# A change to a kernel

A Trainium2 kernel in raw Bass. Each change is traced through the code before it is run; then its result is given, and at the end why.

## The inputs

The reference program's inputs, by name, type and shape:

~~~text
L0_attn_x: float32 [1, 4096, 256]
L0_attn_Wq: float32 [256, 256]
L0_attn_bq: float32 [256]
L0_attn_Wk: float32 [256, 256]
L0_attn_bk: float32 [256]
L0_attn_Wv: float32 [256, 256]
L0_attn_bv: float32 [256]
L0_attn_Wo: float32 [256, 256]
L0_attn_bo: float32 [256]
L0_ffn_w1_w: float32 [1024, 256]
L0_ffn_w1_s: float32 [1024]
L0_ffn_w2_w: float32 [1024, 256]
L0_ffn_w2_s: float32 [1024]
L0_ffn_h1_w: float32 [1024, 1024]
L0_ffn_h1_s: float32 [1024]
L0_ffn_h2_w: float32 [1024, 1024]
L0_ffn_h2_s: float32 [1024]
L0_ffn_w3_w: float32 [256, 1024]
L0_ffn_w3_s: float32 [256]
~~~

## The kernel

This version passes the check below. Parts that the changes do not touch are left out, as marked.

~~~python
import concourse.bass as bass
from concourse import mybir
from contextlib import ExitStack
import numpy as np
F32 = mybir.dt.float32
F32R = mybir.dt.float32r
BF16 = mybir.dt.bfloat16
ACT = mybir.ActivationFunctionType
ALU = mybir.AluOpType
AX = mybir.AxisListType
P = 128
T = 4096
D = 256
DH = D // P
HEADS = 16
HD = D // HEADS
CH = 512
NCH = T // CH
TPC = CH // P
NT = T // P
QUAD = 4
NQUAD = HEADS // QUAD
F = 1024
FK = F // P
VW = HD + 1
VROW = HEADS * VW + (32 - VW)
PARTS = 3
TERMS = [(0, 0), (0, 1), (1, 0), (1, 1), (0, 2), (2, 0)]
SROWS = HD * len(TERMS)
TURN = -1
TURN_LAG = 4
SLACK = 28 * CH
FIRST_EARLY = 3
FIRST_AHEAD = 4
RING_R = 4
RING_K = 3
RING_P = 4
MASKED = -1e30
EPS = 1e-5
def project(nc, block, keep, io, qp_d, kp_d, v_d, front):
    PAIRS = 2
    NU = PAIRS * NCH
    BUFS = 3
    SLOTS = 3
    with ExitStack() as ctx:
        def sb(name, shape, dt=F32):
            return ctx.enter_context(nc.sbuf_tensor("pr_" + name, shape, dt))
        def sem(name):
            return keep.enter_context(nc.semaphore("pr_" + name))
        w = [sb(f"w{a}", [P, DH, D]) for a in "qkv"]
        bias = sb("bias", [P, 2 * PAIRS])
        xt = sb("xt", [P, BUFS, DH, CH])
        cos = sb("cos", [P, BUFS, CH])
        sin = sb("sin", [P, BUFS, CH])
        lin = sb("lin", [P, 2, 2, CH])
        t1 = sb("t1", [P, 2, 2, CH])
        t2 = sb("t2", [P, 2, CH])
        full = sb("full", [P, 2, 2, CH])
        rest = sb("rest", [P, 2, 2, CH])
        parts = sb("parts", [P, SLOTS, PARTS, 2, CH], BF16)
        vals = sb("vals", [P, 2, 2, HEADS, VW])
        main_ps = [ctx.enter_context(nc.psum_tensor(f"pr_main{i}", [P, CH], F32)) for i in range(4)]
        v_ps = [ctx.enter_context(nc.psum_tensor(f"pr_v{i}", [P, 2, D], F32)) for i in range(2)]
        w_loaded = [sem(f"w{a}_loaded") for a in "qkv"]
        bias_loaded = sem("bias_loaded")
        x_loaded = [sem(f"x_loaded{u}") for u in range(BUFS)]
        cos_loaded = [sem(f"cos_loaded{u}") for u in range(BUFS)]
        sin_loaded = [sem(f"sin_loaded{u}") for u in range(BUFS)]
        v_ones = sem("v_ones")
        main_ready = sem("main_ready")
        lin_ready = sem("lin_ready")
        t1_ready = sem("t1_ready")
        t2_ready = sem("t2_ready")
        full_ready = sem("full_ready")
        hi_ready = sem("hi_ready")
        rest_ready = sem("rest_ready")
        mid_ready = sem("mid_ready")
        parts_ready = sem("parts_ready")
        parts_stored = [sem(f"parts_stored{s}") for s in range(SLOTS)]
        v_ready = sem("v_ready")
        v_taken = sem("v_taken")
        v_stored = [sem(f"v_stored{s}") for s in range(2)]
        def load_weight(queue, i, name):
            queue.dma_start(w[i][:, :, :], io[name].rearrange("(c p) o -> p c o", p=P)).then_inc(w_loaded[i], 16)
        def load(queue, n):
            u = n % BUFS
            queue.dma_start(xt[:, u, :, :], io["xT"][n]).then_inc(x_loaded[u], 16)
            queue.dma_start(cos[:, u, :], io["cos"][n]).then_inc(cos_loaded[u], 16)
            queue.dma_start(sin[:, u, :], io["sin"][n]).then_inc(sin_loaded[u], 16)
        @block.tensor
        def _(pe):
            def main(g):
                n, m = divmod(g, PAIRS)
                if m == 0:
                    pe.wait_ge(x_loaded[n % BUFS], 16 * (n // BUFS + 1))
                if n == 0:
                    pe.wait_ge(w_loaded[m], 16)
                for half in range(2):
                    if g >= 2:
                        pe.wait_ge(lin_ready, 2 * (g - 2) + half + 1)
                        pe.wait_ge(t2_ready, 2 * (g - 2) + half + 1)
                    bank = main_ps[2 * (g % 2) + half]
                    for c in range(DH):
                        last = nc.tensor.matmul(bank[:, :], w[m][:, c, half * P:(half + 1) * P], xt[:, n % BUFS, c, :],
                                                start=(c == 0), stop=(c == DH - 1))
                    last.then_inc(main_ready, 1)
            def values(n, i):
                if n == 0 and i == 0:
                    pe.wait_ge(w_loaded[2], 16)
                if n > 0:
                    pe.wait_ge(v_taken, 2 * (n - 1) + i + 1)
                for j in range(2):
                    tile = slice((2 * i + j) * P, (2 * i + j + 1) * P)
                    for c in range(DH):
                        last = nc.tensor.matmul(v_ps[i][:, j, :], xt[:, n % BUFS, c, tile], w[2][:, c, :],
                                                start=(c == 0), stop=(c == DH - 1))
                last.then_inc(v_ready, 1)
            for g in range(NU):
                main(g)
                values(*divmod(g, PAIRS))
        @block.scalar
        def _(act):
            def linear(g):
                m = g % PAIRS
                for half in range(2):
                    act.wait_ge(main_ready, 2 * g + half + 1)
                    if g >= 2:
                        act.wait_ge(t1_ready, 2 * (g - 2) + half + 1)
                    nc.scalar.activation(lin[:, g % 2, half, :], main_ps[2 * (g % 2) + half][:, :], ACT.Identity,
                                         bias=bias[:, 2 * m + half:2 * m + half + 1]).then_inc(lin_ready, 1)
            def take_values(n, i):
                if n == 0:
                    act.wait_ge(v_ones, 1)
                else:
                    act.wait_ge(v_stored[i], 32 * n)
                act.wait_ge(v_ready, 2 * n + i + 1)
                nc.scalar.activation(vals[:, i, :, :, 0:HD], v_ps[i][:, :, :].rearrange("p j (h d) -> p j h d", d=HD), ACT.Copy
                                     ).then_inc(v_taken, 1)
            load_weight(act, 0, "WqT")
            act.dma_start(bias[:, :], io["bias"]).then_inc(bias_loaded, 16)
            act.dma_start(cos[:, 0, :], io["cos"][0]).then_inc(cos_loaded[0], 16)
            act.dma_start(sin[:, 0, :], io["sin"][0]).then_inc(sin_loaded[0], 16)
            for n in range(1, BUFS):
                load(act, n)
            act.wait_ge(bias_loaded, 16)
            linear(0)
            for g in range(NU + 1):
                if g + 1 < NU:
                    linear(g + 1)
                if g < NU:
                    take_values(*divmod(g, PAIRS))
                    act.wait_ge(full_ready, 2 * g + 2)
                    if g >= SLOTS:
                        act.wait_ge(parts_stored[g % SLOTS], 16 * 2 * (g // SLOTS))
                    nc.scalar.activation(parts[:, g % SLOTS, 0, :, :], full[:, g % 2, :, :], ACT.Copy).then_inc(hi_ready, 1)
                if g >= 1:
                    act.wait_ge(rest_ready, g)
                    nc.scalar.activation(parts[:, (g - 1) % SLOTS, 1, :, :], rest[:, (g - 1) % 2, :, :], ACT.Copy
                                         ).then_inc(mid_ready, 1)
                n, m = divmod(g, PAIRS)
                if m == 1 and 1 <= n and n - 1 + BUFS < NCH:
                    act.wait_ge(v_ready, 2 * n)
                    act.wait_ge(t1_ready, 2 * PAIRS * n)
                    act.wait_ge(t2_ready, 2 * PAIRS * n)
                    load(act, n - 1 + BUFS)
        @block.gpsimd
        def _(pool):
            nc.gpsimd.memset(vals[:, :, :, :, :], 1.0).then_inc(v_ones, 1)
            nc.gpsimd.memset(front.vq[:, NT * QUAD * VW:], 0.0).then_inc(front.pad_ready, 1)
            for g in range(NU):
                n, m = divmod(g, PAIRS)
                if m == 0:
                    pool.wait_ge(cos_loaded[n % BUFS], 16 * (n // BUFS + 1))
                for half in range(2):
                    pool.wait_ge(lin_ready, 2 * g + half + 1)
                    if g >= 2:
                        pool.wait_ge(full_ready, 2 * (g - 2) + half + 1)
                    nc.gpsimd.tensor_tensor(t1[:, g % 2, half, :], lin[:, g % 2, half, :], cos[:, n % BUFS, :], ALU.mult
                                            ).then_inc(t1_ready, 1)
        @block.vector
        def _(dve):
            dve.wait_ge(bias_loaded, 16)
            for g in range(NU + 2):
                n, m = divmod(g, PAIRS)
                if g < NU:
                    if m == 0:
                        dve.wait_ge(sin_loaded[n % BUFS], 16 * (n // BUFS + 1))
                    for half in range(2):
                        dve.wait_ge(lin_ready, 2 * g + half + 1)
                        if g >= 1:
                            dve.wait_ge(full_ready, 2 * (g - 1) + 2 - half)
                        nc.vector.scalar_tensor_tensor(out=t2[:, half, :], in0=main_ps[2 * (g % 2) + half][:, :],
                                                       scalar=bias[:, 2 * m + half:2 * m + half + 1], in1=sin[:, n % BUFS, :],
                                                       op0=ALU.add, op1=ALU.mult).then_inc(t2_ready, 1)
                if 1 <= g <= NU:
                    dve.wait_ge(hi_ready, g)
                    if g >= 3:
                        dve.wait_ge(parts_ready, g - 2)
                    nc.vector.tensor_tensor(rest[:, (g - 1) % 2, :, :], full[:, (g - 1) % 2, :, :], parts[:, (g - 1) % SLOTS, 0, :, :],
                                            ALU.subtract).then_inc(rest_ready, 1)
                if g < NU:
                    dve.wait_ge(t2_ready, 2 * g + 2)
                    for half, op in enumerate((ALU.subtract, ALU.add)):
                        dve.wait_ge(t1_ready, 2 * g + half + 1)
                        nc.vector.tensor_tensor(full[:, g % 2, half, :], t1[:, g % 2, half, :], t2[:, 1 - half, :], op
                                                ).then_inc(full_ready, 1)
                if 2 <= g:
                    dve.wait_ge(mid_ready, g - 1)
                    nc.vector.tensor_tensor(parts[:, (g - 2) % SLOTS, 2, :, :], rest[:, (g - 2) % 2, :, :],
                                            parts[:, (g - 2) % SLOTS, 1, :, :], ALU.subtract).then_inc(parts_ready, 1)
        @block.sync
        def _(sp):
            sp.dma_start(xt[:, 0, :, :], io["xT"][0]).then_inc(x_loaded[0], 16)
            load_weight(sp, 2, "WvT")
            load_weight(sp, 1, "WkT")
            for dst, src in ((front.ident32, "ident"), (front.mask32, "mask"), (front.causal, "causal")):
                sp.dma_start(dst[:, :], io[src]).then_inc(front.consts_loaded, 16)
            sp.dma_start(front.kst[SROWS:SROWS + PARTS, :, :].rearrange("p h t -> p (h t)").bitcast(F32), io["ones"]).then_inc(front.ones_loaded, 16)
            for g in range(NU):
                n, m = divmod(g, PAIRS)
                early = n - 2
                if 0 <= early < FIRST_EARLY:
                    if m == 0:
                        for slot in range(SLOTS):
                            sp.wait_ge(parts_stored[slot], 16 * 2 * len(range(slot, PAIRS * (early + 1), SLOTS)))
                    front.load_first(sp, qp_d, kp_d, early, range(m, len(TERMS), PAIRS))
                sp.wait_ge(parts_ready, g + 1)
                for half in range(2):
                    sp.dma_start((qp_d, kp_d)[m].rearrange("a (p f) n t -> f p a n t", f=2)[half, :, :, n, :],
                                 parts[:, g % SLOTS, :, half, :]).then_inc(parts_stored[g % SLOTS], 16)
                sp.wait_ge(v_taken, g + 1)
                for j in range(2):
                    sp.dma_start(v_d[:, :, n, 2 * m + j, :].rearrange("q p e -> p q e"),
                                 vals[:, m, j, :, :].rearrange("p (q h) e -> p q (h e)", q=NQUAD)
                                 ).then_inc(v_stored[m], 16)
            for s in range(SLOTS):
                sp.wait_ge(parts_stored[s], 16 * 2 * len(range(s, NU, SLOTS)))
            for i in range(2):
                sp.wait_ge(v_stored[i], 32 * NCH)
    return dict(lin_ready=(lin_ready, 2 * NU), t2_ready=(t2_ready, 2 * NU), v_taken=(v_taken, 2 * NCH),
                v_stored0=(v_stored[0], 32 * NCH), v_stored1=(v_stored[1], 32 * NCH))
def attend_plan():
    blocks = []
    for quad in range(NQUAD):
        blocks += [(quad, c) for c in (range(NCH) if quad % 2 == 0 else reversed(range(NCH)))]
    units = [(n, i, h, s) for n, (_, c) in enumerate(blocks) for i in range(TPC) for h in range(QUAD) for s in range(c + 1)]
    groups = [(n, j) for n, (_, c) in enumerate(blocks) for j in range(TPC * (c + 1))]
    last_unit = {x[0]: k for k, x in enumerate(units)}
    turn_after = {min(k + TURN_LAG, len(units) - 1): n for n, k in last_unit.items()}
    rows = []
    for k, x in enumerate(units):
        rows.append(x)
        if k in turn_after:
            rows.append((turn_after[k], TURN, 0, 0))
    return blocks, rows, groups
def row_width(c, i, s):
    return CH if s < c else (i + 1) * P
def key_start(c, j):
    return max(0, j * P - c * CH)
def rows_before_keys(blocks, rows, groups):
    turn_at = {n: r for r, (n, i, _, _) in enumerate(rows) if i == TURN}
    size = [QUAD * TPC * (c * CH + (TPC + 1) * P // 2) for _, c in blocks]
    total = sum(size)
    before, r, row_cols, key_cols, start = [], 0, 0, 0, 0
    for n, j in groups:
        c = blocks[n][1]
        for h in range(QUAD):
            if (j, h) == (0, 0):
                start = key_cols
            rise = size[n + 1] if n + 1 < NQUAD * NCH else 0
            lead = size[n] + (key_cols - start) * (rise - size[n]) // size[n]
            if blocks[n][0] not in (0, NQUAD - 1):
                lead = max(size)
            goal = min(total, key_cols + lead + SLACK)
            while r < len(rows) and (row_cols < goal or rows[r][1] == TURN):
                m, i, _, s = rows[r]
                row_cols += 0 if i == TURN else row_width(blocks[m][1], i, s)
                r += 1
            assert r > turn_at[n]
            before.append(r)
            key_cols += CH - key_start(c, j)
    assert r == len(rows)
    return before
def attend(nc, block, keep, io, qp_d, kp_d, v_d, max_d, o_d, front, prep, projected):
    blocks, rows, groups = attend_plan()
    before = rows_before_keys(blocks, rows, groups)
    NB = len(blocks)
    NG = len(groups)
    last_row = {n: r for r, (n, i, _, _) in enumerate(rows) if i != TURN}
    turn_at = {n: r for r, (n, i, _, _) in enumerate(rows) if i == TURN}
    last_group = {n: g for g, (n, _) in enumerate(groups)}
    out_after = {min(g + 1, NG - 1): n for n, g in last_group.items()}
    diagonal_at = [r for r, (n, i, _, s) in enumerate(rows) if i != TURN and s == blocks[n][1]]
    diagonal = {r: k for k, r in enumerate(diagonal_at)}
    MR = PARTS * QUAD * TPC
    PREP_QUAD = NQUAD - 1
    prep_block = blocks.index((PREP_QUAD, NCH - 1))
    rows_done = min(g for g in range(NG) if before[QUAD * g + QUAD - 1] == len(rows))
    with ExitStack() as ctx:
        def sb(name, shape, dt=F32):
            return ctx.enter_context(nc.sbuf_tensor("at_" + name, shape, dt))
        def sem(name):
            return keep.enter_context(nc.semaphore("at_" + name))
        qst = [front.qst, sb("q_stack1", [P, NCH, QUAD, CH], BF16)]
        kst = [front.kst, sb("k_stack1", [P, QUAD, T], BF16)]
        vq = [front.vq, sb("values1", [P, NT * QUAD * VW + 32 - VW])]
        probs = sb("probs", [P, RING_P, QUAD, CH])
        outs = sb("outs", [P, 2, CH])
        ident32, mask32, masked = front.ident32, front.mask32, front.masked
        ident = sb("ident", [P, P], BF16)
        mask = sb("mask", [P, P], BF16)
        causal = front.causal
        segmax = sb("segmax", [P, 2, QUAD * TPC, NCH])
        negmax = sb("negmax", [P, QUAD * TPC])
        maxrest = sb("maxrest", [P, QUAD * TPC])
        maxparts = sb("maxparts", [P, 2, PARTS, QUAD * TPC], BF16)
        maxrows = sb("maxrows", [MR, 2, P], BF16)
        row_ps = [ctx.enter_context(nc.psum_tensor(f"at_row{i}", [P, CH], F32)) for i in range(RING_R)]
        key_ps = [ctx.enter_context(nc.psum_tensor(f"at_key{i}", [P, CH], F32)) for i in range(RING_K)]
        o_ps = ctx.enter_context(nc.psum_tensor("at_o", [P, CH], F32))
        consts_ready = sem("consts_ready")
        pad_ready = sem("pad_ready")
        ones_loaded = [front.ones_loaded, sem("ones_loaded1")]
        first_loaded = front.first_loaded
        stacks_loaded = [sem(f"stacks_loaded{q}") for q in range(NQUAD)]
        values_loaded = [sem(f"values_loaded{q}") for q in range(NQUAD)]
        rows_ready = sem("rows_ready")
        rows_taken = sem("rows_taken")
        split = sem("split")
        maxparts_ready = sem("maxparts_ready")
        max_spilled = sem("max_spilled")
        max_stored = [sem(f"max_stored{i}") for i in range(4)]
        keys_ready = sem("keys_ready")
        probs_ready = sem("probs_ready")
        probs_used = sem("probs_used")
        out_taken = sem("out_taken")
        out_stored = [sem(f"out_stored{i}") for i in range(2)]
        @block.gpsimd
        def _(pool):
            def load(u, quad):
                q_v = qp_d.rearrange("a (q h d) n t -> a q d h n t", q=NQUAD, d=HD)
                k_v = kp_d.rearrange("a (q h d) n t -> a q d h (n t)", q=NQUAD, d=HD)
                start = 6 if quad == 1 else last_group[(quad - 1) * NCH - 1] + 1
                for r, (qa, ka) in enumerate(TERMS):
                    part = slice(r * HD, (r + 1) * HD)
                    for h in range(QUAD):
                        pool.wait_ge(probs_used, start + 7 * (QUAD * r + h) // 2)
                        pool.dma_start(qst[u][part, :, h, :], q_v[qa, quad, :, h]).then_inc(stacks_loaded[quad], 16)
                        pool.dma_start(kst[u][part, h, :], k_v[ka, quad, :, h]).then_inc(stacks_loaded[quad], 16)
            def load_values(u, quad):
                pool.dma_start(vq[u][:, 0:NT * QUAD * VW], v_d[quad].rearrange("p n i e -> p (n i e)")
                               ).then_inc(values_loaded[quad], 16)
            for i in range(2):
                pool.wait_ge(*projected[f"v_stored{i}"])
            load_values(0, 0)
            nc.gpsimd.memset(vq[1][:, NT * QUAD * VW:], 0.0).then_inc(pad_ready, 1)
            for quad in range(1, NQUAD):
                load(quad % 2, quad)
                load_values(quad % 2, quad)
            pool.wait_ge(probs_used, last_group[PREP_QUAD * NCH - 1] + 1)
            prep.fill(pool)
            prep.inverse_root(pool, 0)
        @block.sync
        def _(sp):
            def store_max(n):
                u, c = blocks[n][0] % 2, blocks[n][1]
                sp.wait_ge(rows_taken, turn_at[n] + 1)
                sp.dma_start(max_d[n].rearrange("a (r x) -> (a r) x", x=P), maxrows[:, n % 2, :]).then_inc(max_spilled, 16)
                sp.wait_ge(max_spilled, 16 * (n + 1))
                if n >= 4:
                    sp.wait_ge(max_stored[n % 4], 16 * (n // 4))
                sp.dma_start(qst[u][SROWS:SROWS + PARTS, c, :, :].rearrange("a h t -> a (h t)"), max_d[n]
                             ).then_inc(max_stored[n % 4], 16)
            def store_out(n):
                quad, c = blocks[n]
                sp.wait_ge(out_taken, n + 1)
                for h in range(QUAD):
                    sp.dma_start(o_d[c, :, quad * QUAD + h, :], outs[32 * h:32 * h + VW, n % 2, :]).then_inc(out_stored[n % 2], 16)
            sp.dma_start(kst[1][SROWS:SROWS + PARTS, :, :].rearrange("p h t -> p (h t)").bitcast(F32), io["ones"]).then_inc(ones_loaded[1], 16)
            for c in range(FIRST_EARLY, FIRST_AHEAD):
                front.load_first(sp, qp_d, kp_d, c)
            done = 0
            for g in range(NG):
                for h in range(QUAD):
                    for r in range(done, before[QUAD * g + h]):
                        n, i, _, _ = rows[r]
                        if i == TURN:
                            store_max(n)
                            if n + FIRST_AHEAD < NCH:
                                front.load_first(sp, qp_d, kp_d, n + FIRST_AHEAD)
                    done = before[QUAD * g + h]
                if g in out_after:
                    n = out_after[g]
                    store_out(n)
                    if n == prep_block:
                        prep.load_consts(sp)
                    if n == prep_block + 1:
                        sp.wait_ge(out_stored[prep_block % 2], 16 * QUAD * (prep_block // 2 + 1))
                        prep.load(sp, 0)
                if g == rows_done:
                    prep.spread(sp, 0)
            prep.store_x1(sp, 0)
        @block.tensor
        def _(pe):
            def row_unit(r):
                n, i, h, s = rows[r]
                if r >= RING_R:
                    pe.wait_ge(rows_taken, r - RING_R + 1)
                bank = row_ps[r % RING_R]
                if i == TURN:
                    if n == 0:
                        pe.wait_ge(consts_ready, 2)
                    pe.wait_ge(maxparts_ready, n + 1)
                    nc.tensor.matmul(bank[0:MR, 0:P], maxparts[:, n % 2, :, :].rearrange("p a r -> p (a r)"), ident[:, :],
                                     start=True, stop=True).then_inc(rows_ready, 1)
                    return
                quad, c = blocks[n]
                u = quad % 2
                w = row_width(c, i, s)
                last = nc.tensor.matmul(bank[:, 0:w], qst[u][0:SROWS, c, h, i * P:(i + 1) * P],
                                        kst[u][0:SROWS, h, s * CH:s * CH + w], start=True, stop=True)
                last.then_inc(rows_ready, 1)
            def key_unit(g, h):
                n, j = groups[g]
                quad, c = blocks[n]
                u = quad % 2
                m = QUAD * g + h
                q0 = key_start(c, j)
                if m >= RING_K:
                    pe.wait_ge(probs_ready, m - RING_K + 1)
                bank = key_ps[m % RING_K]
                last = nc.tensor.matmul(bank[:, q0:CH], kst[u][0:SROWS + PARTS, h, j * P:(j + 1) * P],
                                        qst[u][0:SROWS + PARTS, c, h, q0:CH], start=True, stop=(j < TPC * c))
                if j >= TPC * c:
                    last = nc.tensor.matmul(bank[:, q0:q0 + P], ident[:, :], mask[:, :], start=False, stop=True)
                last.then_inc(keys_ready, 1)
            def values(g):
                n, j = groups[g]
                quad, c = blocks[n]
                u = quad % 2
                q0 = key_start(c, j)
                if j == 0 and n > 0:
                    pe.wait_ge(out_taken, n)
                if j == 0 and n % NCH == 0:
                    pe.wait_ge(values_loaded[quad], 16)
                    if quad == 1:
                        pe.wait_ge(pad_ready, 1)
                pe.wait_ge(probs_ready, QUAD * (g + 1))
                for h in range(QUAD):
                    at = j * QUAD * VW + h * VW
                    last = nc.tensor.matmul(o_ps[32 * h:32 * h + 32, q0:CH], vq[u][:, at:at + 32],
                                            probs[:, g % RING_P, h, q0:CH], start=(j == 0), stop=(g == last_group[n]))
                last.then_inc(probs_used, 1)
            pe.wait_ge(*projected["lin_ready"])
            pe.wait_ge(*projected["t2_ready"])
            pe.wait_ge(front.pad_ready, 1)
            done = 0
            for g, (n, j) in enumerate(groups):
                for h in range(QUAD):
                    for r in range(done, before[QUAD * g + h]):
                        m, i, head, s = rows[r]
                        if (i, head, s) == (0, 0, 0):
                            quad, c = blocks[m]
                            if quad == 0:
                                pe.wait_ge(first_loaded[c], 12 * 16)
                            elif m % NCH == 0:
                                pe.wait_ge(stacks_loaded[quad], 2 * QUAD * len(TERMS) * 16)
                        row_unit(r)
                    done = before[QUAD * g + h]
                    if (n, j, h) == (0, 0, 0):
                        pe.wait_ge(*projected["v_taken"])
                    if j == 0 and h == 0:
                        if n % NCH == 0 and n < 2 * NCH:
                            pe.wait_ge(ones_loaded[n // NCH], 16)
                        pe.wait_ge(max_stored[n % 4], 16 * (n // 4 + 1))
                    key_unit(g, h)
                if g > 0:
                    values(g - 1)
                i = g - rows_done - 4
                if i == 0:
                    pe.wait_ge(rows_taken, len(rows))
                if 0 <= i < TPC:
                    prep.project(pe, 0, i, row_ps[i // 2])
                if i == 12:
                    prep.turn(pe, 0, row_ps)
            values(NG - 1)
        @block.vector
        def _(dve):
            def segment(r):
                n, i, h, s = rows[r]
                w = row_width(blocks[n][1], i, s)
                dve.wait_ge(rows_ready, r + 1)
                if s == blocks[n][1]:
                    if diagonal[r] >= 2:
                        dve.wait_ge(rows_taken, diagonal_at[diagonal[r] - 2] + 1)
                    nc.vector.tensor_tensor_reduce(out=masked[:, diagonal[r] % 2, 0:w], in0=row_ps[r % RING_R][:, 0:w], in1=causal[:, CH - w:CH],
                                                   scale=1.0, scalar=MASKED, op0=ALU.add, op1=ALU.max,
                                                   accum_out=segmax[:, n % 2, h * TPC + i, s:s + 1]).then_inc(rows_taken, 1)
                    return
                nc.vector.tensor_reduce(segmax[:, n % 2, h * TPC + i, s:s + 1], row_ps[r % RING_R][:, 0:w],
                                        op=ALU.max, axis=AX.X).then_inc(rows_taken, 1)
            def finish(n):
                c = blocks[n][1]
                dve.wait_ge(rows_taken, last_row[n] + 1)
                nc.vector.tensor_reduce(negmax[:, :], segmax[:, n % 2, :, 0:c + 1], op=ALU.max, axis=AX.X, negate=True
                                        ).then_inc(split, 1)
                dve.wait_ge(split, 4 * n + 1)
                nc.vector.tensor_copy(maxparts[:, n % 2, 0, :], negmax[:, :]).then_inc(split, 1)
                dve.wait_ge(split, 4 * n + 2)
                nc.vector.tensor_tensor(maxrest[:, :], negmax[:, :], maxparts[:, n % 2, 0, :], ALU.subtract).then_inc(split, 1)
                dve.wait_ge(split, 4 * n + 3)
                nc.vector.tensor_copy(maxparts[:, n % 2, 1, :], maxrest[:, :]).then_inc(split, 1)
                dve.wait_ge(split, 4 * n + 4)
                nc.vector.tensor_tensor(maxparts[:, n % 2, 2, :], maxrest[:, :], maxparts[:, n % 2, 1, :], ALU.subtract
                                        ).then_inc(maxparts_ready, 1)
            def take_turn(r):
                n = rows[r][0]
                dve.wait_ge(rows_ready, r + 1)
                if n >= 2:
                    dve.wait_ge(max_spilled, 16 * (n - 1))
                nc.vector.tensor_copy(maxrows[:, n % 2, :], row_ps[r % RING_R][0:MR, 0:P]).then_inc(rows_taken, 1)
            dve.wait_ge(front.consts_loaded, 48)
            nc.vector.tensor_copy(ident[:, :], ident32[:, :]).then_inc(consts_ready, 1)
            nc.vector.tensor_copy(mask[:, :], mask32[:, :]).then_inc(consts_ready, 1)
            for r, (n, i, _, _) in enumerate(rows):
                if i == TURN:
                    take_turn(r)
                else:
                    segment(r)
                    if r == last_row[n]:
                        finish(n)
                        if n == NB - 2:
                            prep.invert_den(dve, 0)
            dve.wait_ge(prep.consts_loaded, prep.CONSTS)
            prep.scale(dve, 0)
            dve.wait_ge(prep.filled, 1)
            prep.norm(dve, 0, row_ps)
            for i, (high, low) in enumerate((front.w1, front.w2)):
                dve.wait_ge(prep.w_loaded[i], 16)
                split_weight(dve, high[:, :, :], low[:, :, :], front.w_raw[i][:, :, :], prep.w_split, 2 * i)
                if i == 0:
                    prep.split_x1t(dve, 0, row_ps)
        @block.scalar
        def _(act):
            def take_out(n):
                act.wait_ge(probs_used, last_group[n] + 1)
                if n >= 2:
                    act.wait_ge(out_stored[n % 2], 16 * QUAD * (n // 2))
                nc.scalar.activation(outs[:, n % 2, :], o_ps[:, :], ACT.Copy).then_inc(out_taken, 1)
            for g, (n, j) in enumerate(groups):
                q0 = key_start(blocks[n][1], j)
                if g >= RING_P:
                    act.wait_ge(probs_used, g - RING_P + 1)
                for h in range(QUAD):
                    m = QUAD * g + h
                    act.wait_ge(keys_ready, m + 1)
                    nc.scalar.activation(probs[:, g % RING_P, h, q0:CH], key_ps[m % RING_K][:, q0:CH], ACT.Exp, scale=HD ** -0.5
                                         ).then_inc(probs_ready, 1)
                if g in out_after:
                    take_out(out_after[g])
    return dict(probs_used=(probs_used, NG), probs_ready=(probs_ready, QUAD * NG), out_taken=(out_taken, NB),
                out_stored0=(out_stored[0], 16 * QUAD * (NB // 2)), out_stored1=(out_stored[1], 16 * QUAD * (NB // 2)))
class Front:
    def __init__(self, nc, ctx):
        W = DH * F
        STACK = NCH * QUAD * CH // 2
        VALUES = (NT * QUAD * VW + 32 - VW + 7) // 8 * 8
        X1T = 2 * DH * CH
        SMALL = 2 * P + 4 * FK + D + 64
        base = -(-nc.sbuf_base // 32) * 32
        ctx.enter_context(nc.sbuf_tensor("fr_words", [P, 2 * STACK + VALUES + 2 * X1T + SMALL], F32))
        def place(name, at, shape, dt=F32):
            return nc.alloc_sbuf_tensor_at("fr_" + name, shape, dt, offset=base + 4 * at)
        def sem(name):
            return ctx.enter_context(nc.semaphore("fr_" + name))
        self.qst = place("q_stack", 0, [P, NCH, QUAD, CH], BF16)
        self.kst = place("k_stack", STACK, [P, QUAD, T], BF16)
        self.vq = place("values", 2 * STACK, [P, NT * QUAD * VW + 32 - VW])
        self.w1 = [place(f"w1_{a}", k * W, [P, DH, F], F32R) for k, a in enumerate("hl")]
        self.w2 = [place(f"w2_{a}", (2 + k) * W, [P, DH, F], F32R) for k, a in enumerate("hl")]
# ... lines 581 to 609 left out
        self.consts_loaded = sem("consts_loaded")
        self.pad_ready = sem("pad_ready")
        self.ones_loaded = sem("ones_loaded")
        self.first_loaded = [sem(f"first_loaded{c}") for c in range(NCH)]
# ... lines 614 to 618 left out
    def h2_part(self, b, c):
        return self.h2[:, 4 * b:4 * b + 4, c * P:(c + 1) * P]
    def split_h2(self, nc, dve, m, c, source):
        src = source[c // 4][:, c % 4, :].rearrange("p (a t) -> p a t", t=P)
        nc.vector.tensor_copy(self.h2_part(0, c), src).then_inc(self.h2_high, 1)
        dve.wait_ge(self.h2_high, m * FK + (c + 1))
        nc.vector.tensor_tensor(self.h2_part(1, c), src, self.h2_part(0, c).bitcast(F32), ALU.subtract).then_inc(self.h2_ready, 1)
    def load_first(self, queue, qp_d, kp_d, c, terms=range(len(TERMS))):
        q_v = qp_d.rearrange("a (q h d) n t -> a q d n h t", q=NQUAD, d=HD)
        k_v = kp_d.rearrange("a (q h d) n t -> a q d n h t", q=NQUAD, d=HD)
        for r in terms:
            qa, ka = TERMS[r]
            part = slice(r * HD, (r + 1) * HD)
            queue.dma_start(self.qst[part, c, :, :], q_v[qa, 0, :, c]).then_inc(self.first_loaded[c], 16)
            queue.dma_start(self.kst[part, :, c * CH:(c + 1) * CH], k_v[ka, 0, :, c]).then_inc(self.first_loaded[c], 16)
def split_weight(dve, high, low, raw, split, done):
    dve.tensor_copy(high, raw).then_inc(split, 1)
    dve.wait_ge(split, done + 1)
    dve.tensor_tensor(low, raw, high.bitcast(F32), ALU.subtract).then_inc(split, 1)
class Prepare:
    def __init__(self, nc, ctx, io, front, o_d, x1_d, den_d):
        def sem(name):
            return ctx.enter_context(nc.semaphore("pp_" + name))
        self.nc, self.io, self.front = nc, io, front
        self.o_d, self.x1_d, self.den_d = o_d, x1_d, den_d
        self.den = ctx.enter_context(nc.sbuf_tensor("pp_den", [P, 2, HEADS * CH // P], F32))
# ... lines 645 to 666 left out
    def fill(self, pool):
        front = self.front
        self.nc.gpsimd.memset(front.power[:, :], -0.5).then_inc(self.filled, 1)
        pool.wait_ge(self.filled, 1)
    def load_consts(self, queue):
# ... lines 672 to 678 left out
    CONSTS = 16 * 6
    COPIES = P // HEADS
    def load(self, queue, n):
        u, c = n % 2, NCH - 1 - n
        queue.dma_start(self.den[:, u, :], self.o_d[c, HD].rearrange("h (a b) -> (h a) b", b=HEADS * CH // P)
                        ).then_inc(self.den_loaded[u], 16)
        queue.dma_start(self.front.o[:, u, :, :], self.o_d[c, 0:HD].rearrange("(a e) h t -> (e h) a t", a=DH)
                        ).then_inc(self.o_loaded[u], 16)
        queue.dma_start(self.front.x[:, u, :, :], self.io["x"].rearrange("(n i p) d -> n p i d", i=TPC, p=P)[c]
                        ).then_inc(self.x_loaded[u], 16)
# ... lines 689 to 697 left out
    def store_x1(self, queue, n):
        queue.wait_ge(self.x1_ready, TPC * (n + 1))
        queue.dma_start(self.x1_d[n], self.front.x1[:, :, :]).then_inc(self.x1_stored, 16)
    def inverse_root(self, pool, n):
        pool.wait_ge(self.var_ready, n + 1)
        self.nc.gpsimd.tensor_tensor(self.front.rstd[:, :], self.front.var[:, :], self.front.power[:, :], ALU.pow
                                     ).then_inc(self.rstd_ready, 1)
    def project(self, pe, n, i, bank):
# ... lines 706 to 719 left out
    def invert_den(self, dve, n):
        dve.wait_ge(self.den_loaded[n % 2], 16 * (n // 2 + 1))
        self.nc.vector.reciprocal(self.den[:, n % 2, :], self.den[:, n % 2, :]).then_inc(self.den_ready, 1)
# ... lines 723 to 733 left out
    NORM = 4
# ... lines 735 to 771 left out
def widen(nc, block, keep, io, h2_d, front, prep, attended):
    with ExitStack() as ctx:
        def sb(name, shape, dt=F32):
            return ctx.enter_context(nc.sbuf_tensor("wi_" + name, shape, dt))
        def sem(name):
            return keep.enter_context(nc.semaphore("wi_" + name))
# ... lines 778 to 786 left out
        fb = [ctx.enter_context(nc.psum_tensor(f"wi_f{i}", [P, CH], F32)) for i in range(4)]
        pb = [ctx.enter_context(nc.psum_tensor(f"wi_p{i}", [P, CH], F32)) for i in range(2)]
# ... lines 789 to 797 left out
        h2_stored = [sem(f"h2_stored{s}") for s in range(2)]
        @block.gpsimd
        def _(pool):
            for n in range(1, NCH):
                prep.inverse_root(pool, n)
        @block.sync
        def _(sp):
            sp.wait_ge(*attended["probs_used"])
            for i in range(2):
                sp.wait_ge(*attended[f"out_stored{i}"])
            for k in range(FK):
                sp.dma_start(h1w_raw[:, :, k * P:(k + 1) * P],
                             io["h1T"].rearrange("(c p) f -> p c f", p=P)[:, :, k * P:(k + 1) * P]).then_inc(h1w_loaded[k], 16)
                if k == 1:
                    prep.load(sp, 1)
            for n in range(NCH):
                if n + 1 < NCH:
                    prep.spread(sp, n + 1)
                if n + 2 < NCH:
                    prep.load(sp, n + 2)
                if n == NCH - 1:
                    sp.wait_ge(prep.turned, DH * NCH)
                    sp.wait_ge(prep.x1_stored, 16 * NCH)
                    for c in range(FK):
                        sp.dma_start(front.h2w_raw[:, c, :], io["h2T"][c * P:(c + 1) * P, :]).then_inc(front.h2w_loaded, 16)
                    for s in range(2):
                        sp.wait_ge(h2_stored[s], 16 * FK // 2)
                    for b in range(2):
                        sp.dma_start(front.h2f[b][:, :, :], h2_d[0][:, b * FK // 2:(b + 1) * FK // 2, :]).then_inc(front.h2_loaded, 16)
                for k in range(FK):
                    if k == FK - 1 and n + 1 < NCH:
                        prep.store_x1(sp, n + 1)
                    sp.wait_ge(hid_taken, n * FK + k + 1)
                    sp.dma_start(h2_d[n, :, k, :], h2[:, k % 2, :]).then_inc(h2_stored[k % 2], 16)
            for s in range(2):
                sp.wait_ge(h2_stored[s], 16 * NCH * FK // 2)
            sp.wait_ge(prep.x1_stored, 16 * NCH)
        @block.tensor
        def _(pe):
            def product(bank, w, moving, count, cols, made=None, before=0):
                m = 0
                for c in range(count):
                    if made is not None:
                        pe.wait_ge(made, before + c + 1)
                    for a, b in ((0, 0), (0, 1), (1, 0)):
                        last = nc.tensor.matmul(bank[:, :], w[a][:, c, cols], moving(b, c),
                                                start=(m == 0), stop=(m == 3 * count - 1))
                        m += 1
                return last
            pe.wait_ge(prep.w_split, 4)
            for name in ("probs_ready", "out_taken"):
                pe.wait_ge(*attended[name])
            for n in range(NCH):
                x1t = front.x1t[n % 2]
                pe.wait_ge(prep.x1t_ready, DH * (n + 1))
                for k in range(FK):
                    cols = slice(k * P, (k + 1) * P)
                    if k >= 2:
                        pe.wait_ge(pair_taken, n * FK + k - 1)
                    elif n > 0:
                        pe.wait_ge(hid_taken, (n - 1) * FK + 6 + 2 * k)
                    product(fb[2 * (k % 2)], front.w1, lambda b, c: x1t[:, b, c, :], DH, cols)
                    product(fb[2 * (k % 2) + 1], front.w2, lambda b, c: x1t[:, b, c, :], DH, cols).then_inc(pair_ready, 1)
                for k in range(FK):
                    if n + 1 < NCH and k == 4:
                        pe.wait_ge(prep.x1t_ready, DH * (n + 1))
                        for i in range(TPC):
                            prep.project(pe, n + 1, i, pb[i // 2])
                    if n + 1 < NCH and k == 7:
                        prep.turn(pe, n + 1, pb)
                    if n == 0:
                        pe.wait_ge(h1w_split, 2 * (k + 1))
                    if k < 4:
                        pe.wait_ge(pair_taken, n * FK + 7 + k // 2)
                    else:
                        pe.wait_ge(hid_taken, n * FK + k - 3)
                    product(fb[k % 4], h1w, lambda b, c: h1[b][:, c, :], FK, slice(k * P, (k + 1) * P),
                            h1_ready if k == 0 else None, FK * n).then_inc(hid_ready, 1)
        @block.scalar
        def _(act):
            act.wait_ge(prep.consts_loaded, prep.CONSTS)
            for n in range(NCH):
                for k in range(FK):
                    act.wait_ge(pair_ready, n * FK + (k + 1))
                    nc.scalar.activation(silu[:, k % 2, :], fb[2 * (k % 2)][:, :], ACT.Silu, scale=front.s1[:, k:k + 1]
                                         ).then_inc(silu_ready, 1)
                for k in range(FK):
                    act.wait_ge(hid_ready, n * FK + (k + 1))
                    if n * FK + k >= 2:
                        act.wait_ge(h2_stored[k % 2], 16 * (n * FK // 2 + k // 2))
                    nc.scalar.activation(h2[:, k % 2, :], fb[k % 4][:, :], ACT.Gelu, scale=front.hs[:, k:k + 1]
                                         ).then_inc(hid_taken, 1)
        @block.vector
        def _(dve):
            def split_h1w(k):
                cols = slice(k * P, (k + 1) * P)
                dve.wait_ge(h1w_loaded[k], 16)
                split_weight(dve, h1w[0][:, :, cols], h1w[1][:, :, cols], h1w_raw[:, :, cols], h1w_split, 2 * k)
            for n in range(NCH):
                for k in range(FK):
                    if n + 1 < NCH and k == 4:
                        prep.invert_den(dve, n + 1)
                    dve.wait_ge(silu_ready, n * FK + (k + 1))
                    nc.vector.scalar_tensor_tensor(out=gated[:, k % 2, :], in0=fb[2 * (k % 2) + 1][:, :],
                                                   scalar=front.s2[:, k:k + 1], in1=silu[:, k % 2, :],
                                                   op0=ALU.mult, op1=ALU.mult).then_inc(pair_taken, 1)
                    dve.wait_ge(pair_taken, n * FK + (k + 1))
                    nc.vector.tensor_copy(h1[0][:, k, :], gated[:, k % 2, :]).then_inc(h1_high, 1)
                    dve.wait_ge(h1_high, n * FK + (k + 1))
                    nc.vector.tensor_tensor(h1[1][:, k, :], gated[:, k % 2, :], h1[0][:, k, :].bitcast(F32), ALU.subtract
                                            ).then_inc(h1_ready, 1)
                    if n == 0 and k in (3, 5):
                        split_h1w((k - 3) // 2)
                if n == 0:
                    for k in range(2, FK):
                        split_h1w(k)
                if n + 1 < NCH:
                    prep.scale(dve, n + 1)
                    prep.norm(dve, n + 1, pb)
                    prep.split_x1t(dve, n + 1, pb)
                else:
                    dve.wait_ge(pair_ready, NCH * FK)
                    dve.wait_ge(front.h2w_loaded, FK * 16)
                    for c in range(FK):
                        split_weight(dve, front.h2w_high[:, c, :], front.h2w_low[:, c, :], front.h2w_raw[:, c, :],
                                     front.h2w_split, 2 * c)
                    dve.wait_ge(front.h2_loaded, 32)
                    for c in range(FK):
                        dve.wait_ge(hid_ready, n * FK + c + 1)
                        front.split_h2(nc, dve, 0, c, front.h2f)
    return dict(hid_ready=(hid_ready, NCH * FK), hid_taken=(hid_taken, NCH * FK))
def narrow(nc, block, keep, io, x1_d, h2_d, out, front, widened):
    with ExitStack() as ctx:
        def sb(name, shape, dt=F32):
            return ctx.enter_context(nc.sbuf_tensor("na_" + name, shape, dt))
        def sem(name):
            return keep.enter_context(nc.semaphore("na_" + name))
# ... lines 935 to 951 left out
        hb = [ctx.enter_context(nc.psum_tensor(f"na_h{i}", [P, CH], F32)) for i in range(4)]
        yb = [ctx.enter_context(nc.psum_tensor(f"na_y{i}", [P, CH], F32)) for i in range(2)]
# ... lines 954 to 972 left out
        NORM = 3
# ... lines 974 to 979 left out
        def h2_count(m, u):
            return (m + (2 - u)) * 16
        @block.gpsimd
        def _(pool):
            nc.gpsimd.memset(power[:, :], -0.5).then_inc(power_ready, 1)
            pool.wait_ge(power_ready, 1)
            with pool.Fori(0, NCH - 1) as n:
                pool.wait_ge(var_ready, n + 1)
                nc.gpsimd.tensor_tensor(rstd[:, :], var[:, :], power[:, :], ALU.pow).then_inc(rstd_ready, 1)
            for p in range(2):
                pair = slice(2 * p, 2 * p + 2)
                pool.wait_ge(var_ready, NCH + p)
                nc.gpsimd.tensor_tensor(rstd[:, pair], var[:, pair], power[:, pair], ALU.pow).then_inc(rstd_ready, 1)
        @block.sync
        def _(sp):
            sp.dma_start(hs[:, :], io["hs2"]).then_inc(consts_loaded, 16)
            sp.dma_start(s3[:, :], io["s3"].partition_broadcast(P)).then_inc(consts_loaded, 16)
            def load_h2(n, u):
                for b in range(2):
                    sp.dma_start(h2f[u][b][:, :, :], h2_d[n][:, b * FK // 2:(b + 1) * FK // 2, :]).then_inc(h2_loaded[u], 16)
            sp.wait_ge(front.h2_loaded, 32)
            sp.sem_inc(h2_loaded[0], 32)
            load_h2(1, 1)
            sp.dma_start(x1[:, :, :], x1_d[0]).then_inc(x1_loaded, 16)
            sp.sem_inc(out_stored, 16)
            for n in range(NCH):
                if n + 2 < NCH:
                    sp.wait_ge(h2_ready, n * FK + FK)
                    load_h2(n + 2, n % 2)
                if n + 1 < NCH:
                    sp.wait_ge(y_scaled, n + 1)
                    sp.dma_start(x1[:, :, :], x1_d[n + 1]).then_inc(x1_loaded, 16)
                rows = out.rearrange("(n i p) d -> n p i d", i=TPC, p=P)[NCH - 1 - n]
                if n + 1 < NCH:
                    sp.wait_ge(out_ready, n * TPC + TPC)
                    sp.dma_start(rows, y[:, :, :]).then_inc(out_stored, 16)
                else:
                    for p in range(2):
                        pair = slice(2 * p, 2 * p + 2)
                        sp.wait_ge(out_ready, n * TPC + 2 * p + 2)
                        sp.dma_start(rows[:, pair, :], y[:, pair, :]).then_inc(out_stored, 16)
            sp.wait_ge(out_stored, 16 * (NCH + 2))
        @block.tensor
        def _(pe):
            pe.wait_ge(*widened["hid_taken"])
            pe.wait_ge(front.h2w_split, 2 * FK)
            pe.sem_inc(y_ready, 2)
            pe.sem_inc(hid_ready, FK)
            def body(n, u, prepare, fetch):
                for k in range(FK):
                    pe.wait_ge(hid_taken, n * FK + (k + 1))
                    cols = slice(k * P, (k + 1) * P)
                    m = 0
                    for c in range(FK):
                        if k == 0:
                            pe.wait_ge(h2_ready, n * FK + (c + 1))
                        for a, b in ((0, 0), (0, 1), (1, 0)):
                            last = nc.tensor.matmul(hb[k % 4][:, :], h2w[a][:, c, cols], front.h2_part(b, c),
                                                    start=(m == 0), stop=(m == 3 * FK - 1))
                            m += 1
                    last.then_inc(hid_ready, 1)
                pe.wait_ge(weight_split, 2)
                for i in range(TPC):
                    tile = slice(i * P, (i + 1) * P)
                    m = 0
                    for c in range(FK):
                        if i == 0:
                            pe.wait_ge(h3_ready, n * FK + (c + 1 + 2))
                        for a, b in ((0, 0), (0, 1), (1, 0)):
                            last = nc.tensor.matmul(yb[i // 2][:, (i % 2) * D:(i % 2 + 1) * D], h3[b][:, c, tile],
                                                    w3[a][:, c, :], start=(m == 0), stop=(m == 3 * FK - 1))
                            m += 1
                    if i % 2:
                        last.then_inc(y_ready, 1)
            chunks(pe, body)
        @block.scalar
        def _(act):
            act.dma_start(w3_raw[:, :, :], io["w3T"].rearrange("(c p) o -> p c o", p=P)).then_inc(w3_loaded, 16)
            act.sem_inc(hid_taken, 4)
            act.wait_ge(consts_loaded, 32)
            def body(n, u, prepare, fetch):
                for k in range(FK):
                    act.wait_ge(hid_ready, n * FK + (k + 1 + FK))
                    act.wait_ge(h3_ready, n * FK + (k + 1))
                    nc.scalar.activation(h3f[:, k % 2, :], hb[k % 4][:, :], ACT.Gelu, scale=hs[:, k:k + 1]
                                         ).then_inc(hid_taken, 1)
            chunks(act, body)
# ... lines 1067 to 1141 left out
_SHAPES = {
# ... lines 1143 to 1149 left out
def build(nc, io, out):
    qp_d = nc.dram_tensor("q_parts", [PARTS, D, NCH, CH], BF16, kind="Internal").ap()
    kp_d = nc.dram_tensor("k_parts", [PARTS, D, NCH, CH], BF16, kind="Internal").ap()
    v_d = nc.dram_tensor("values", [NQUAD, P, NCH, TPC, QUAD * VW], F32, kind="Internal").ap()
    max_d = nc.dram_tensor("maxima", [NQUAD * NCH, PARTS, QUAD * CH], BF16, kind="Internal").ap()
    o_d = nc.dram_tensor("outputs", [NCH, VW, HEADS, CH], F32, kind="Internal").ap()
    x1_d = nc.dram_tensor("x1", [NCH, P, TPC, D], F32, kind="Internal").ap()
    h2_d = nc.dram_tensor("hidden2", [NCH, P, FK, CH], F32, kind="Internal").ap()
    den_d = nc.dram_tensor("denominators", [NCH, HEADS, CH], F32, kind="Internal").ap()
    with ExitStack() as ctx:
        front = Front(nc, ctx)
        prep = Prepare(nc, ctx, io, front, o_d, x1_d, den_d)
        block = ctx.enter_context(nc.Block())
        projected = project(nc, block, ctx, io, qp_d, kp_d, v_d, front)
        attended = attend(nc, block, ctx, io, qp_d, kp_d, v_d, max_d, o_d, front, prep, projected)
        widened = widen(nc, block, ctx, io, h2_d, front, prep, attended)
        narrow(nc, block, ctx, io, x1_d, h2_d, out, front, widened)
def shape_constants():
    theta = np.float32(2500.0) ** (np.float32(-2.0) * np.arange(HD // 2, dtype=np.float32) / np.float32(HD))
    angle = np.arange(1, T + 1, dtype=np.float32)[None, :] * np.tile(theta, P // (HD // 2))[:, None]
# ... lines 1170 to 1180 left out
def kernel(**inputs):
# ... lines 1182 to 1185 left out
    def columns(v):
        return v.reshape(-1, P).T
    def halves(v):
        return v.reshape(HEADS, 2, HD // 2, -1).transpose(1, 0, 2, 3).reshape(D, -1)
# ... lines 1190 to 1202 left out
    io = {k: nc.dram_tensor("in_" + k, s, F32, kind="ExternalInput").ap() for k, s in _SHAPES.items()}
    out = nc.dram_tensor("out", [T, D], F32, kind="ExternalOutput").ap()
# ... lines 1205 to 1208 left out
~~~

## The check

Each version is built for the chip and then run in the instruction-level simulator with its race detector on. The run must end, and the outputs must be finite and agree with the reference within bounds. A version can fail by a data race, a semaphore race, a deadlock, NaN or inf, wrong values, a read of memory that it has not written, or a refusal by the build. The simulator fills memory that was never written with NaN and refuses most reads of bytes that still belong to an earlier tile.

## Change 1, to the kernel above

~~~diff
--- before.py
+++ after.py
@@ -210,29 +210,33 @@
                                             parts[:, (g - 2) % SLOTS, 1, :, :], ALU.subtract).then_inc(parts_ready, 1)
         @block.sync
         def _(sp):
+            def store_parts(g):
+                sp.wait_ge(parts_ready, g + 1)
+                for half in range(2):
+                    sp.dma_start((qp_d, kp_d)[g % PAIRS].rearrange("a (p f) n t -> f p a n t", f=2)[half, :, :, g // PAIRS, :],
+                                 parts[:, g % SLOTS, :, half, :]).then_inc(parts_stored[g % SLOTS], 16)
             sp.dma_start(xt[:, 0, :, :], io["xT"][0]).then_inc(x_loaded[0], 16)
             load_weight(sp, 2, "WvT")
             load_weight(sp, 1, "WkT")
             for dst, src in ((front.ident32, "ident"), (front.mask32, "mask"), (front.causal, "causal")):
                 sp.dma_start(dst[:, :], io[src]).then_inc(front.consts_loaded, 16)
             sp.dma_start(front.kst[SROWS:SROWS + PARTS, :, :].rearrange("p h t -> p (h t)").bitcast(F32), io["ones"]).then_inc(front.ones_loaded, 16)
-            for g in range(NU):
+            for g in range(NU + 2):
                 n, m = divmod(g, PAIRS)
-                early = n - 2
+                if g < NU:
+                    sp.wait_ge(v_taken, g + 1)
+                    for j in range(2):
+                        sp.dma_start(v_d[:, :, n, 2 * m + j, :].rearrange("q p e -> p q e"),
+                                     vals[:, m, j, :, :].rearrange("p (q h) e -> p q (h e)", q=NQUAD)
+                                     ).then_inc(v_stored[m], 16)
+                if g >= 2:
+                    store_parts(g - 2)
+                early = n - 3
                 if 0 <= early < FIRST_EARLY:
                     if m == 0:
                         for slot in range(SLOTS):
                             sp.wait_ge(parts_stored[slot], 16 * 2 * len(range(slot, PAIRS * (early + 1), SLOTS)))
                     front.load_first(sp, qp_d, kp_d, early, range(m, len(TERMS), PAIRS))
-                sp.wait_ge(parts_ready, g + 1)
-                for half in range(2):
-                    sp.dma_start((qp_d, kp_d)[m].rearrange("a (p f) n t -> f p a n t", f=2)[half, :, :, n, :],
-                                 parts[:, g % SLOTS, :, half, :]).then_inc(parts_stored[g % SLOTS], 16)
-                sp.wait_ge(v_taken, g + 1)
-                for j in range(2):
-                    sp.dma_start(v_d[:, :, n, 2 * m + j, :].rearrange("q p e -> p q e"),
-                                 vals[:, m, j, :, :].rearrange("p (q h) e -> p q (h e)", q=NQUAD)
-                                 ).then_inc(v_stored[m], 16)
             for s in range(SLOTS):
                 sp.wait_ge(parts_stored[s], 16 * 2 * len(range(s, NU, SLOTS)))
             for i in range(2):
~~~

### Trace

1. The diff has one hunk, in the `@block.sync` body of `project`.
- New helper `store_parts(g)`: the wait `parts_ready >= g + 1` and the two stores of `parts[:, g % SLOTS]` into `qp_d`/`kp_d`, each adding 16 to `parts_stored[g % 3]`.
- The loop runs to `NU + 2` = 18 trips.
- The `vals` stores (wait `v_taken >= g + 1`, `v_stored[m]`) move to the head of the trip.
- The parts store lags two trips: `store_parts(g - 2)`.
- `early` becomes `n - 3`; the `parts_stored` waits and `front.load_first` move behind the parts store, with unchanged values.

2. Indices. `g % PAIRS` and `g // PAIRS` equal the old `m` and `n` of the stored unit. Trips 2..17 store units 0..15, each once. Trips 0..15 store `vals` with n = 0..7. Slot 0 gets units 0, 3, ..., 15: 6 × 32 = 192; slots 1 and 2 get 160. These match the final waits `16 * 2 * len(range(s, NU, SLOTS))`. No operand, shape or space changes.

3. Can the new SP order close a cycle? SP trip g waits `v_taken >= g+1`, then `parts_ready >= g-1`.
- `take_values` of unit g (ACT trip g) needs `v_stored[i] >= 32 * n`, filled by SP trip g-2, and `v_ready >= g+1`. Before it stands `linear(g+1)`, needing PE `main(g+1)`, which needs `t2_ready` of unit g-1 from DVE trip g-1.
- `parts_ready` = g-1 comes from DVE trip g, `parts[:, (g - 2) % SLOTS, 2]`. That trip first needs `lin_ready` of unit g, `hi_ready >= g` (ACT trip g-1), `t1_ready` of unit g and `mid_ready >= g-1` (ACT trip g-1).
- The hi copy in ACT trip g waits `parts_stored[g % 3] >= 32 * (g // 3)`: the store of unit g-3, issued in SP trip g-1.
- Trip 3: ACT needs unit 0 stored, by SP trip 2, which needs ACT trip 2's `take_values` and DVE trip 2, which needs ACT trip 1. Trip 15: unit 12, SP trip 14. SP trips 16 and 17 need `parts_ready` 15 and 16 from DVE trips 16 and 17, which need ACT trips 15 and 16.
Every edge points to an earlier trip or an earlier line of the same trip, except `linear(g+1)` on PE `main(g+1)`, which itself needs only work of earlier trips, so the order is acyclic.

4. Reuse of `vals` and `parts`. The `vals` store of unit g follows `v_taken >= g+1`; the next write of `vals[:, i]` follows `act.wait_ge(v_stored[i], 32 * n)`. SP issues the next pair on `v_stored[m]` only after `v_taken >= g+3`, which ACT raises after that wait, so 32·n is met by one set of DMAs only. For `parts`, part 0 of unit g follows ACT's `parts_stored` wait, part 1 follows on ACT a trip later, part 2 follows `mid_ready`. Both buffers stay guarded.

5. The `parts_stored` waits on SP, by hand. They occur at m = 0 with early = 0, 1, 2, so n = 3, 4, 5 and g = 6, 8, 10.
- g = 6: units 0..4 are issued (unit 4 on the line just above). Waits: `len(range(0,2,3))` = 1, so slot 0 >= 32, slot 1 >= 32, slot 2 >= 0. Issued: slot 0 units 0, 3; slot 1 units 1, 4; slot 2 unit 2.
- g = 8: units 0..6 issued. Waits: 64, 32, 32. Issued: slot 0 units 0, 3, 6 (96); slot 1 units 1, 4; slot 2 units 2, 5.
- g = 10: units 0..8 issued. Waits: 64, 64, 64. Issued: 96 on each slot.
In the passing code the waits stood at g = 4, 6, 8 before that trip's store, with units 0..3, 0..5, 0..7 issued. At g = 4 slot 0 held units 0 and 3 against a wait of 32; at g = 6 slots 1 and 2 held 64 against 32; at g = 8 slots 0 and 1 held 96 against 64. A later DMA pair was therefore already in flight on the semaphore at the wait; what needs testing is whether it can fill the count.

6. Can unit u+3's increments meet a wait meant for unit u? The Trainium skill, DMA: Bandwidth & Descriptors, warns that two DMAs in flight on one semaphore let the later one's completions fill the count for the earlier one, and that completion is not FIFO per issuing engine. The test is whether both can be in flight together. `store_parts(u+3)` begins with `sp.wait_ge(parts_ready, u + 4)`. The chain behind it:
- DVE trip u+5 raises `parts_ready` to u+4 after `dve.wait_ge(mid_ready, u + 4)`.
- `mid_ready` = u+4 comes from ACT trip u+4, after ACT trip u+3 passed `act.wait_ge(parts_stored[g % SLOTS], 16 * 2 * (g // SLOTS))`.
- At that ACT wait, unit u+3's store cannot have been issued, so the value 32·((u+3)//3) is the full count of units up to u in that slot.
With numbers: g = 6, unit 4 issues only after ACT trip 4 saw slot 1 >= 32. g = 8, unit 6 only after ACT trip 6 saw slot 0 >= 64; units 4 and 5 after slots 1 and 2 >= 32. g = 10, units 6, 7, 8 after ACT trips 6, 7, 8 saw 64 on each slot. Each waited value is reached, in order, before any further increment is issued. The SP waits are already met when reached and name one set of DMAs.

7. ACT's own waits with later stores: unit g's store depends on ACT trip g having passed its wait, so no later increment precedes it. The lag only delays the store of unit g-3.

8. DRAM reads of `load_first`. Chunk `early` reads `q_v[qa, 0, :, c]` and `k_v[ka, 0, :, c]`, written by units 2c and 2c+1. Chunk 0: units 0, 1 (slots 0, 1 >= 32). Chunk 1: unit 2 (slot 2 >= 32), unit 3 (slot 0 >= 64). Chunk 2: unit 4 (slot 1 >= 64), unit 5 (slot 2 >= 64). The m = 1 half (g = 7, 9, 11) is issued later on SP, behind the same waits. Concurrent stores write `[..., g // PAIRS, :]` with n = 2 and up at g = 6, 3 and up at g = 8, 4 and up at g = 10: other chunks, disjoint bytes.

9. Counts for `attend`. Terms 0, 2, 4 at m = 0 and 1, 3, 5 at m = 1 give 6 × 2 × 16 = 192 = `12 * 16` on `first_loaded[0..2]`. At trips 16 and 17 `early` = 5, out of range, so nothing loads twice. Destinations in `front.qst`/`front.kst` rows 0..95 have no other writer in `project`; the ones occupy rows 96..98.

10. Pool's loads of quads 1..3 read all chunks of `qp_d`/`kp_d`. The last stores now issue after the last `vals` store, so `v_stored` no longer sits behind them. Is the read still ordered? The first load waits `probs_used >= 6`, which needs `key_unit`, which follows `pe.wait_ge(max_stored[0], 16)`. That DMA is issued by SP in `attend`, after the final waits `parts_stored[s]` = 192, 160, 160 in `project`. The same final waits cover `load_first` for chunks 3..7. `load_values(0, 0)` still follows `v_stored` = 256 on both semaphores.

11. Weighing. No cycle, every count agrees, and every DRAM read follows a full completion count. The riskiest new access is the wait at g = 6, 8, 10 placed directly behind a fresh store on the same `parts_stored` semaphore; `sp.wait_ge(parts_ready, g + 1)` with ACT's `parts_stored` wait behind it closes it. Second comes Pool's read of the last chunks, closed by SP's final `parts_stored` waits and `max_stored`. A semaphore race is the residual risk; the version is expected to pass.

Verdict before the run: it passes the check (chance of passing: 88 in 100).

### Result

The version failed with a data race.

~~~text
RaceCondition: Single-core race (core 0)
WRITE(at_values1) without proper synchronization with prior op READ(pr_parts) that updates pr_parts_stored1 to 144, but this WRITE only waited on pr_parts_stored1 >= 128. The prior op is SDMA packets on HWDGE queue of SP (qSPDynamicHW) engines 0,1,2,3,4,5,6,7,8,9,10,11,12,13,14,15 (#101 on engine 0).
Prior Instruction I-1065 :  SP DMACopy wait:S[pr_parts_ready]>=14 out=[dt.bfloat16@k_parts_set+3072:[[8192, 128], [1048576, 3], [1, 512]]] in=[dt.bfloat16@pr_parts_set+3072:[[9216, 128], [1024, 3], [1, 512]]] queue=qSPDynamicHW mode=Copy oob_is_err=True cce_op=AluOpType.bypass single_packet=False ant_dge_precooked=True  update:S[pr_parts_stored1]+=16
Current Instruction I-1083 :  PL Memset out=[dt.float32@at_values1_set+2176:[[2191, 128], [1, 15]]] mode=Const constant=0  update:S[at_pad_ready]++1
~~~

## Trying a fix

Pool's pad memset of `vq[1]` (`at_values1`) reuses bytes of `pr_parts` slot 1. SP may still be storing unit 13 there: `parts_ready` >= 14, first half, taking `parts_stored[1]` from 128 to 144. Pool waits only for `v_stored`. Formerly that sufficed: all parts stores preceded the last `vals` store in SP's rings, and a later write follows an earlier read. Now `store_parts(g - 2)` issues units 13, 14 and 15 behind that store, so Pool is assured of units 1, 4, 7 and 10 only, 4 × 32 = 128. Step 10 checked the DRAM reads, not this SBUF write. The memset needs the full counts 192, 160, 160. Waiting there keeps the lag; waiting for all slots avoids reliance on layout. The `kst[1]` ones and `probs` already follow SP's final waits.

~~~diff
--- before.py
+++ after.py
@@ -243,5 +243,6 @@
                 sp.wait_ge(v_stored[i], 32 * NCH)
     return dict(lin_ready=(lin_ready, 2 * NU), t2_ready=(t2_ready, 2 * NU), v_taken=(v_taken, 2 * NCH),
-                v_stored0=(v_stored[0], 32 * NCH), v_stored1=(v_stored[1], 32 * NCH))
+                v_stored0=(v_stored[0], 32 * NCH), v_stored1=(v_stored[1], 32 * NCH),
+                **{f"parts_stored{s}": (parts_stored[s], 16 * 2 * len(range(s, NU, SLOTS))) for s in range(SLOTS)})
 def attend_plan():
     blocks = []
@@ -358,4 +359,6 @@
                 pool.wait_ge(*projected[f"v_stored{i}"])
             load_values(0, 0)
+            for s in range(3):
+                pool.wait_ge(*projected[f"parts_stored{s}"])
             nc.gpsimd.memset(vq[1][:, NT * QUAD * VW:], 0.0).then_inc(pad_ready, 1)
             for quad in range(1, NQUAD):
~~~

The memset now follows every read of `pr_parts`, including both halves of units 13, 14 and 15. The counts equal SP's final waits, and no increment follows them. SP reaches those stores without Pool's `attend` work, so no cycle opens; `pad_ready` is needed only at quad 1. No buffer or semaphore is added. The remaining risk is another reuse of `project` memory that the first race hid; the printed writers are ordered. Chance of passing: 92 in 100.

The patched version passed the check.

The pass confirms that the memset's write is now ordered behind the parts stores; no run tested the three waits one by one, and the patched version was not run on a chip. The patch cures the fault and keeps the two-trip lag. By the printed shapes the memset touches slot 1 alone, so it needs only slot 1's full count of 160, not all three counts, and the waits for slots 0 and 2 order more than these bytes need. The patch gives up running that memset beside the last parts stores.

## Why change 1 failed

The deciding rule comes from the code's reuse of one SBUF range: a write under the new name must follow the last read under the old one. Before the change the order within each of SP's rings, of an earlier read before a later write, together with the full `v_stored` counts protected the memset, with no wait on `parts_stored` for that read. On a chip the memset could zero 30 bf16 key values per partition before they are stored, depending on timing (not run).

The trace in hindsight. Step 10 saw the lost order, "so `v_stored` no longer sits behind them", but skipped the Pool line after `load_values(0, 0)`, the memset of `vq[1]`, which had no other wait. It never asked whether `values1` had bytes of its own. The separate `ExitStack` blocks of `project` and `attend`, with the printed shapes and padding ignored, put `values1` near byte 65536 and `parts` near 67600..86031 from a likely common base, and these overlap.

Step 4's "Both buffers stay guarded" holds only for reuse inside `project`; the reads of units 13, 14 and 15 were not checked against later owners.

Step 8 is off by one: stores still in flight can have n = 1 and up at g = 6, 2 and up at g = 8, 3 and up at g = 10. They remain disjoint from the chunk read.

Step 11 ranked the wrong risks: it named a semaphore race as the residual risk and expected a pass, while the fault was a data race on reused SBUF.

To carry over. When a change moves a phase's last stores behind the DMA whose semaphore the next phase waits on, list each instruction that only that wait ordered after those stores, and check whether it writes bytes that the moved stores may still be reading.
